# A change to a kernel

A Trainium2 kernel in raw Bass. Each change is traced through the code before it is run; then its result is given, and at the end why.

## The inputs

From the reference program:

~~~python
kernel_name = 'mk_vit_tower_cls_d2_tok_img768_r4_66144b'
~~~

The reference program's inputs, by name, type and shape:

~~~text
x: float32 [32, 3, 64, 64]
cls_tok: float32 [1, 1, 192]
L0_tok_W: float32 [192, 768]
L0_tok_b: float32 [192]
L0_attn_w_qkv: float32 [192, 576]
L0_attn_b_qkv: float32 [576]
L0_attn_w_l: float32 [12, 12]
L0_attn_b_l: float32 [12]
L0_attn_w_w: float32 [12, 12]
L0_attn_b_w: float32 [12]
L0_attn_w_proj: float32 [192, 192]
L0_attn_b_proj: float32 [192]
L0_ffn_norm_scale: float32 [192]
L0_ffn_gate_w: float32 [16, 192]
L0_ffn_gate_b: float32 [16]
L0_ffn_mlp1_w: float32 [16, 768, 192]
L0_ffn_mlp1_b: float32 [16, 768]
L0_ffn_mlp2_w: float32 [16, 192, 384]
L0_ffn_mlp2_b: float32 [16, 192]
L1_attn_Wb: float32 [192, 192]
L1_attn_bb: float32 [192]
L1_attn_Wd: float32 [192, 1]
L1_attn_bd: float32 [1]
L1_attn_Wi: float32 [192, 192]
L1_attn_bi: float32 [192]
L1_attn_gamma: float32 [192]
L1_attn_beta: float32 [192]
L1_ffn_router_w: float32 [192, 8]
L1_ffn_wi: float32 [8, 192, 768]
L1_ffn_wo: float32 [8, 768, 192]
~~~

## The kernel

This version passes the check below. Parts that the changes do not touch are left out, as marked.

~~~python
import math
from contextlib import ExitStack
import concourse.bass as bass
from concourse import mybir
F32 = mybir.dt.float32
F32R = mybir.dt.float32r
BF16 = mybir.dt.bfloat16
I32 = mybir.dt.int32
ALU = mybir.AluOpType
ACT = mybir.ActivationFunctionType
AX_X = mybir.AxisListType.X
IMAGES, PATCHES, DIM = 32, 16, 192
SEQ = PATCHES + 1
TOKENS = IMAGES * SEQ
IMG_TILE = 7
TILE = IMG_TILE * SEQ
NTILES = -(-IMAGES // IMG_TILE)
TILE_IMGS = [min(IMG_TILE, IMAGES - IMG_TILE * i) for i in range(NTILES)]
ROWS = [n * SEQ for n in TILE_IMGS]
HALF = TOKENS // 2
PAD_A = IMAGES // 2 - 2 * IMG_TILE
PAD_B = IMG_TILE - PAD_A
KA, KB = 128, DIM - 128
# ... lines 24 to 27 left out
HROWS = HG * SEQ
HD = HG * HDIM
E0, F0, TOPK = 16, 384, 4
# ... lines 31 to 33 left out
SORTED = [128] * (TOKENS // 128) + [TOKENS % 128]
# ... lines 35 to 44 left out
def layout(blocks):
    at, out = 0, {}
    for name, n in blocks:
        out[name] = (at, n)
        at += n
    return out, at
PK1, PK1_COLS = layout([
    ("ident", 128), ("wqkv_a", 3 * DIM), ("wqkv_b", 3 * DIM), ("bqk", 4), ("wl", 2 * HEADS), ("bl", 2), ("head", HG),
    ("ww", 2 * HEADS), ("delta", SEQ), ("mask", IMG_TILE), ("wp_a", DIM), ("wp_b", DIM), ("bp", DIM)])
# ... lines 54 to 59 stand in the diff
def build(nc, xp, tokw, rows, pk1, pk2, w0, w1, out):
    ctx = ExitStack()
    with ctx:
        def sb(name, shape, dt=F32, stack=ctx):
            return stack.enter_context(nc.sbuf_tensor(name, shape, dt))
# ... lines 65 to 71 stand in the diff
        xw = sb("xw", [128, NTILES, DIM])
        xt = sb("xt", [128, 2, TOKENS])
        stats = sb("stats", [128, NTILES, 6])
        mv = sb("mv", [128, NTILES, 2])
        sd = sb("sd", [128, NTILES])
# ... lines 77 to 81 left out
        gl = sb("gl", [128, NTILES, E0])
        gmax = sb("gmax", [128, NTILES])
        gsum = sb("gsum", [128, NTILES])
        grec = sb("grec", [128, NTILES])
        gexp = sb("gexp", [128, NTILES, E0])
        top8 = sb("top8", [128, NTILES, 8])
        tops = sb("tops", [128, NTILES, 8])
        rest = sb("rest", [128, NTILES, E0])
        same = [sb("same", [128, NTILES, E1])]
        count = sb("count", [128, NTILES])
        comb = sb("comb", [128, NTILES, E0])
        eps_t = sb("eps_t", [128, 1])
        eps2_t = sb("eps2_t", [128, 1])
# ... lines 95 to 101 stand in the diff
        all_ones = sb("all_ones", [128, 128], BF16)
        falling = sb("falling", [128, NTILES, E1])
        falling_in = sb("falling_in", [128, NTILES, E1])
        hot = sb("hot", [128, E1, NTILES], BF16)
        counts = sb("counts", [E1 * NTILES, 128], BF16)
# ... lines 107 to 111 left out
        b1x = sb("b1x", [128, E0 * 6])
        xs = sb("xs", [128, 2, TOKENS], F32R)
        xa_lo = sb("xa_lo", [128, TOKENS], F32R)
# ... lines 115 to 123 left out
        xp_sb = sb("xp_sb", [128, PIXC * TOKENS], stack=early)
        tokw_sb = sb("tokw_sb", [128, PIXC + 1, DIM], stack=early)
        q_sb = sb("q_sb", [128, 2, TOKENS], stack=early)
# ... lines 127 to 129 left out
        k_sb = sb("k_sb", [128, 2, TOKENS], stack=early)
# ... lines 131 to 139 left out
        abd = [sb(f"abd{k}", [128, HEADS, TILE], stack=early) for k in range(3)]
        n = HEADS * TILE
# ... lines 142 to 166 left out
        scan.close()
        late = ExitStack()
        hid_hi = [sb(f"hid_hi{k}", [128, C0, TOKENS], F32R, stack=late) for k in range(2)]
        hid_lo = [sb(f"hid_lo{k}", [128, C0, TOKENS], F32R, stack=late) for k in range(2)]
        w2_hi = [sb(f"w2_hi{k}", [128, 2 * W2C1], F32R, stack=late) for k in range(2)]
# ... lines 172 to 177 stand in the diff
        last = ExitStack()
        sb("under", [128, 15360], stack=last)
        pick = sb("pick", [128, NTILES, TOKENS], F32R, stack=last)
        xcat = sb("xcat", [128, NTILES, 2 * DIM], F32R, stack=last)
        xsrt = sb("xsrt", [128, 3, TOKENS + HALF], F32R, stack=last)
        ysrt = sb("ysrt", [128, 2, TOKENS + HALF], stack=last)
# ... lines 184 to 187 left out
        rows_dram = nc.dram_tensor("rows_dram", (TOKENS, ROW), F32).ap()
        comb_dram = nc.dram_tensor("comb_dram", (E0, TOKENS), F32).ap()
        ps = ctx.enter_context(nc.psum_tensor("ps", [128, 8, 512], F32))
# ... lines 191 to 200 left out
        def rw(name, r=1):
            a, n = RW[name]
            return rows_sb[0:r, a:a + n]
        def tile_cols(i):
            return slice(TILE * i, TILE * i + ROWS[i])
        tokw_in, rows_in, pk1_in, pk2_in, ident_in = (sem(n) for n in ("tokw_in", "rows_in", "pk1_in", "pk2_in", "ident_in"))
        xp_in = [sem(f"xp_in{i}") for i in range(NTILES)]
        cleared = sem("cleared")
        tok_mm, dve_step = sem("tok_mm"), sem("dve_step")
# ... lines 210 to 221 left out
        comb_ready = sem("comb_ready")
        b1_ready, hx_ready, hb_ready = (sem(n) for n in ("b1_ready", "hx_ready", "hb_ready"))
        ct_mm, ct_ready, acc_ready, ot_mm = (sem(n) for n in ("ct_mm", "ct_ready", "acc_ready", "ot_mm"))
# ... lines 225 to 241 left out
        off_ready = sem("off_ready")
        shift4, habs_ready = sem("shift4"), sem("habs_ready")
        stored = sem("stored")
        SORT_BANKS = ((0, 1, 2), (3, 4, 5))
# ... lines 246 to 256 stand in the diff
        HEADS_BANKS = (5, 6, 7, 3, 4)
        ATTEND_BANKS = (0, 1, 2, 3, 4)
        PROJ_BANKS = (5, 6, 7, 0, 1)
        TURN_BANKS = {0: (0, 1, 2, 3, 4), 2: (2, 3, 4, 5, 6), 3: (1, 2, 3, 4, 5), 4: (5, 6, 7, 0, 1)}
# ... lines 261 to 263 left out
        WQ_PARTS = (slice(0, DIM), slice(DIM, 2 * DIM), slice(2 * DIM, 3 * DIM))
        wq_raw = pk1_sb[:, QKV_AT].rearrange("p (c n) -> p c n", c=2)
        GATE_MAX = LIMIT / (1.0 + math.exp(-1.702 * LIMIT))
        LAYERS = [
            dict(E=E0, C=C0, W2=W2C0, dram=w0, s=moe[0]),
# ... lines 269 to 281 left out
        def _(sp):
            tokw_c = tokw.rearrange("p (c d) -> p c d", d=DIM)
            sp.dma_start(tokw_sb[:, 0:EMBED_FIRST, :], tokw_c[:, 0:EMBED_FIRST, :]).then_inc(tokw_in, 16)
            sp.dma_start(tokw_sb[:, EMBED_FIRST:, :], tokw_c[:, EMBED_FIRST:, :]).then_inc(xp_in[0], 16)
            for i in range(1, NTILES):
                cols = slice(PIXC * TILE * i, PIXC * (TILE * i + ROWS[i]))
                sp.dma_start(xp_sb[:, cols], xp[:, cols]).then_inc(xp_in[i], 16)
            sp.dma_start(pk1_sb[:, QKV_AT.start:QKV_TAIL.start], pk1[:, QKV_AT.start:QKV_TAIL.start]).then_inc(qkv_in, 16)
            for half in (slice(0, KB), slice(KB, 128)):
# ... lines 291 to 297 stand in the diff
            for half in (slice(0, KB), slice(KB, 128)):
                sp.dma_start(pk2_sb[half, SPLIT2_TAIL], pk2[0:KB, SPLIT2_TAIL]).then_inc(pk2_in, 16)
            def load1(layer, dram, e, k):
                sp.dma_start(raw1[k][:], dram[bass.ds(e, 1), :, 0:2 * W1C].rearrange("a p c -> (a p) c"))\
                  .then_inc(layer["s"]["raw1"][k], 16)
            def load2(layer, dram, e, k):
                n = layer["W2"]
                sp.dma_start(raw2[k][:, 0:n], dram[bass.ds(e, 1), :, 2 * W1C:2 * W1C + n].rearrange("a p c -> (a p) c"))\
                  .then_inc(layer["s"]["raw2"][k], 16)
            for n, layer in enumerate(LAYERS):
                s = layer["s"]
                for k in range(2):
                    if n:
                        sp.wait_ge(LAYERS[0]["s"]["w1_hi"], 2 * (E0 - 1 + k))
                        sp.wait_ge(LAYERS[0]["s"]["w1_lo"], 2 * (E0 - 1 + k))
                    load1(layer, layer["dram"], k, k)
                    if n:
                        sp.wait_ge(LAYERS[0]["s"]["w2_hi"], E0 - 1 + k)
                        sp.wait_ge(LAYERS[0]["s"]["w2_lo"], 2 * (E0 - 1 + k))
                    load2(layer, layer["dram"], k, k)
                if n == 0:
                    with sp.Fori(0, E0 // 2 - 1) as i:
                        for k in range(2):
                            sp.wait_ge(s["w1_hi"], 4 * i + 2 * k + 2)
                            sp.wait_ge(s["w1_lo"], 4 * i + 2 * k + 2)
                            load1(layer, layer["dram"], 2 * i + 2 + k, k)
                            sp.wait_ge(s["w2_hi"], 2 * i + k + 1)
                            sp.wait_ge(s["w2_lo"], 4 * i + 2 * k + 2)
                            load2(layer, layer["dram"], 2 * i + 2 + k, k)
            for b in range(2, BLOCKS):
                e, k = b, b % 2
                if b == E1:
                    sp.wait_ge(offs_ready, 3)
                    e = sp.value_load(offs[0:1, E1 + 1:E1 + 2], min_val=0, max_val=E1 - 1)
                sp.wait_ge(s["w1_hi"], 2 * b - 2)
                sp.wait_ge(s["w1_lo"], 2 * b - 2)
                load1(LAYERS[1], w1, e, k)
                sp.wait_ge(s["w2_hi"], 2 * b - 2)
                sp.wait_ge(s["w2_lo"], 4 * b - 4)
                load2(LAYERS[1], w1, e, k)
            sp.wait_ge(stored, 16 * len(SORTED))
        @block.scalar
        def _(act):
            a, b = TILE * EMBED_FIRST, TILE * PIXC
            act.dma_start(xp_sb[:, 0:a], xp[:, 0:a]).then_inc(tokw_in, 16)
            act.dma_start(xp_sb[:, a:b], xp[:, a:b]).then_inc(xp_in[0], 16)
            act.dma_start(ident[:], pk1[:, 0:128]).then_inc(ident_in, 16)
            def root(k, i):
                r = ROWS[i]
                act.wait_ge(ln[k]["mean"], i + 1)
                if k == 0 and i == 0:
                    act.wait_ge(cleared, CLEARED)
# ... lines 350 to 395 left out
            def mixed_out(n):
                act.wait_ge(lg_mm, n + 1)
                at = QUARTERS[n]
                act.activation(lg[0:HROWS, at, :], ps[0:HROWS, MIXED_BANKS[n], 0:HALF], ACT.Identity,
                               bias=p1("bl")[0:HROWS, at // 2:at // 2 + 1]).then_inc(lg_ready, 1)
# ... lines 401 to 403 left out
            def spread(i):
                r, ni = ROWS[i], TILE_IMGS[i]
                act.wait_ge(mix_mm, i + 1)
                for b in range(ni):
                    ins = act.activation(abd[i][0:r, :, b * SEQ:(b + 1) * SEQ],
                                         ps[0:r, HEADS_BANKS[i], 0:HEADS * SEQ].rearrange("p (g n) -> p g n", n=SEQ),
                                         ACT.Copy, scale=p1("mask", r)[:, b:b + 1])
                ins.then_inc(abd_act, 1)
# ... lines 412 to 470 left out
            def exps(k, E):
                act.wait_ge(rt[k]["shift"], 1)
                act.activation((comb if k else gexp)[:, :, 0:E], gexp[:, :, 0:E], ACT.Exp).then_inc(rt[k]["exp"], 1)
# ... lines 474 to 542 left out
            exps(0, E0)
            periods(act, E0, period0, 1)
            for hh in range(2):
                act.wait_ge(moe[0]["down"], 6 * E0 - 1 + hh)
                act.activation(acc[:, 0, hh * HALF:(hh + 1) * HALF], ps[:, ACC_BANKS[hh], 0:HALF], ACT.Copy).then_inc(acc_ready, 1)
# ... lines 548 to 566 left out
            for hh in range(2):
                wall_out(ACT.Sigmoid, dec[64 * hh:64 * hh + 64, :], 3, hh).then_inc(dec_ready, 1)
            halves = "p (b t) -> p b t"
            for hh in range(2):
                for c in range(2):
                    bank, a, o = 4 + hh, 64 * c, 64 * hh
# ... lines 573 to 577 left out
            for hh in range(2):
                act.activation(rmat[64 * hh:64 * hh + 64, :, 2, 3, :].rearrange("p t b -> p b t"),
                               ps[0:64, 6 + hh, 0:HALF].rearrange(halves, t=SEQ), ACT.Identity,
# ... lines 581 to 638 left out
            def y_out(b):
                s = moe[1]
                to = 0 if b == 0 else act.value_load(offs[0:1, b:b + 1], min_val=0, max_val=TOKENS)
# ... lines 642 to 644 left out
                act.activation(ysrt[:, 0, bass.ds(to, HALF)], ps[:, Y_BANKS[b % 2][0], 0:HALF], ACT.Copy).then_inc(s["y_act"], 1)
# ... lines 646 to 664 left out
        @block.gpsimd
        def _(pool):
            pool.memset(eps_t[:], EPS).then_inc(cleared, 1)
            pool.memset(eps2_t[:], EPS * EPS).then_inc(cleared, 1)
            pool.memset(hpi_t[:], PI / 2).then_inc(cleared, 1)
# ... lines 670 to 676 stand in the diff
            pool.iota(at_row[:], [[1, TOKENS]], base=0, channel_multiplier=0, allow_small_or_imprecise_dtypes=True)\
                .then_inc(pool_step, 1)
            pool.iota(at_col[:], [[1, 1]], base=0, channel_multiplier=1, allow_small_or_imprecise_dtypes=True)\
                .then_inc(pool_step, 1)
            pool.iota(falling[:], [[0, NTILES], [-1, E1]], base=E1, channel_multiplier=0, allow_small_or_imprecise_dtypes=True)\
                .then_inc(pool_step, 1)
            pool.memset(falling_in[:], -1.0).then_inc(pool_step, 1)
            pool.memset(all_ones[:], 1.0).then_inc(cleared, 1)
            pool.wait_ge(pool_step, 5)
            pool.tensor_copy(falling_in[0:TILE, 0:4, :], falling[0:TILE, 0:4, :]).then_inc(cleared, 1)
            pool.tensor_copy(falling_in[0:ROWS[4], 4, :], falling[0:ROWS[4], 4, :]).then_inc(cleared, 1)
            pool.tensor_scalar(later[:], at_row[:, 0:128], at_col[:], None, ALU.is_gt).then_inc(cleared, 1)
            def low_w1(layer, e, k, pair, reused):
# ... lines 690 to 692 left out
                for n, a in enumerate((0, W1C)):
                    pool.wait_ge(s["w1_hi"], 2 * e + n + 1)
                    pool.tensor_tensor(w1_lo[k][:, a:a + W1C], raw1[k][:, a:a + W1C], w1_hi[k][:, a:a + W1C].bitcast(F32),
                                       ALU.subtract).then_inc(s["w1_lo"], 1)
# ... lines 697 to 699 left out
                pool.tensor_tensor(h[0:r, i, 0:DIM], h[0:r, i, 0:DIM], p1("bp", r), ALU.add).then_inc(hb_ready, 1)
            pool.wait_ge(bv_in, 16)
            for i, r in enumerate(ROWS):
                pool.wait_ge(v_out, i + 1)
                v = v_pad[0:r, i].rearrange("p (q o) (k d) -> p q (o k) d", o=2, k=2)[:, :, 0:4:3, :]
# ... lines 705 to 711 stand in the diff
                pool.dma_start(comb_bc[:, a:b, :], comb_dram[a:b, :].rearrange("e t -> (e t)").partition_broadcast(128)
                               .rearrange("p (e t) -> p e t", t=TOKENS)).then_inc(comb_in[n], 16)
            pool.wait_ge(ln[1]["xn"], NTILES)
            for i, r in enumerate(ROWS):
# ... lines 716 to 723 left out
            pool.memset(xsrt[:, :, TOKENS:].bitcast(F32), 0.0).then_inc(cleared, 1)
# ... lines 725 to 731 left out
            pool.dma_start(hsrt[0:SORTED[n], n, :], rows_dram[128 * n:TOKENS, :]).then_inc(hs_in, 16)
# ... lines 733 to 738 left out
        def _(dve):
            own = [0]
            def mark(ins):
                own[0] += 1
                ins.then_inc(dve_step, 1)
            def then(ins):
                mark(ins)
                dve.wait_ge(dve_step, own[0])
# ... lines 747 to 750 left out
            def normalized(k, src, i):
# ... lines 752 to 755 left out
                dve.tensor_scalar(xn[0:r, i, :], src[0:r, i, 0:DIM], mv[0:r, i, 0:1], rstd[0:r, i:i + 1], ALU.subtract,
                                  ALU.mult).then_inc(s["xn"], 1)
            def low_turned(k, i):
                r, bank, cols = ROWS[i], TURN_BANKS[k][i], tile_cols(i)
                dve.wait_ge(tr[k]["act"], i + 1)
                dve.tensor_tensor(xa_lo[:, cols], ps[:, bank, 0:r], xs[:, 0, cols].bitcast(F32), ALU.subtract)\
                   .then_inc(tr[k]["dve"], 1)
                dve.tensor_tensor(xs[KB:128, 1, cols], ps[0:KB, bank, 128:128 + r], xs[0:KB, 1, cols].bitcast(F32),
                                  ALU.subtract).then_inc(tr[k]["dve"], 1)
# ... lines 765 to 777 left out
            def router():
                s, E, top = rt[0], E0, TOPK
                g, x, c = gl[:], gexp[:], comb[:]
                over = [128, NTILES, E]
                def each(v):
                    return v.unsqueeze(2).to_broadcast(over)
                def normalize(v):
                    then(dve.tensor_reduce(gsum[:], v, AX_X, ALU.add))
                    then(dve.reciprocal(grec[:], gsum[:]))
                def logits():
                    dve.wait_ge(s["mm"], NTILES)
                    bank = ps[:, 3, 0:NTILES * 2 * E].rearrange("p (t a e) -> p t a e", a=2, e=E)
                    for tiles, m in ((slice(0, 4), TILE), (slice(4, 5), ROWS[4])):
                        mark(dve.tensor_reduce(gl[0:m, tiles, :], bank[0:m, tiles].rearrange("p t a e -> p t e a"), AX_X, ALU.add))
                    dve.wait_ge(dve_step, own[0])
                    then(dve.tensor_tensor(g, g, p2("gb").unsqueeze(1).to_broadcast(over), ALU.add))
                    then(dve.tensor_reduce(gmax[:], g, AX_X, ALU.max))
                    dve.tensor_tensor(x, g, each(gmax[:]), ALU.subtract).then_inc(s["shift"], 1)
                def largest():
                    mark(dve.memset(top8[:, :, top:8], 3.0e38))
                    for i in range(NTILES):
                        mark(dve.max(tops[:, i, :], g[:, i, :]))
                    dve.wait_ge(dve_step, own[0])
                    then(dve.tensor_copy(top8[:, :, 0:top], tops[:, :, 0:top]))
                    for i in range(NTILES):
                        mark(dve.match_replace(rest[:, i, :], top8[:, i, :], g[:, i, :], -3.0e38))
                def weights():
                    dve.wait_ge(s["exp"], 1)
# ... lines 806 to 812 stand in the diff
            dve.wait_ge(cleared, CLEARED)
            def embedded(i):
                r = ROWS[i]
                dve.wait_ge(tok_mm, i + 1)
                then(dve.tensor_tensor(h[0:r, i, 0:DIM], ps[0:r, i, 0:DIM], tokw_sb[0:r, PIXC, :], ALU.add))
            def low_wq(n):
                at = WQ_PARTS[n]
                dve.wait_ge(wq_split, n + 1)
                dve.tensor_tensor(wq_lo[:, :, at], wq_raw[:, :, at], wq_hi[:, :, at].bitcast(F32), ALU.subtract).then_inc(wq_low, 1)
# ... lines 822 to 824 left out
            for c in range(2):
                dve.wait_ge(qk_mm, 2 * c + 1)
                dve.tensor_scalar(q_sb[0:HD, c, :].rearrange("p (a b) -> p a b", a=2), ps[0:HD, 4 * c:4 * c + 2, 0:HALF],
                                  p1("bqk")[0:HD, c:c + 1], HDIM ** -0.5, ALU.add, ALU.mult).then_inc(q_ready, 1)
                dve.wait_ge(q_ready, c + 1)
                for g in range(HG):
                    dve.tensor_scalar(qd[0:HD, c, :, g * SEQ:(g + 1) * SEQ], q_sb[0:HD, c, :].rearrange("p (b n) -> p b n", n=SEQ),
                                      p1("head")[0:HD, g:g + 1], None, ALU.mult).then_inc(qd_ready, 1)
            delta = p1("delta", HROWS).unsqueeze(1).to_broadcast([HROWS, 2 * HEADS, SEQ])
            for mix, name in ((lmix, "wl"), (wmix, "ww")):
                dve.tensor_tensor(mix[0:HROWS].rearrange("p a g n -> p (a g) n"),
                                  p1(name, HROWS).unsqueeze(2).to_broadcast([HROWS, 2 * HEADS, SEQ]), delta, ALU.mult)\
                   .then_inc(mixes_ready, 1)
            dve.wait_ge(p2_split, 1)
            dve.tensor_tensor(p2_lo, pk2_sb[:, PK2["wall_a"][0]:PK2_COLS], p2_hi.bitcast(F32), ALU.subtract)\
               .then_inc(p2_split, 1)
            by_image = [HROWS, IMAGES // 2, SEQ]
            def shift(n):
                at = QUARTERS[n]
                x = lg[0:HROWS, at, :].rearrange("p (b m) -> p b m", m=SEQ)
                dve.wait_ge(lg_ready, n + 1)
                then(dve.tensor_reduce(smax[0:HROWS, at, :], x, AX_X, ALU.max))
                dve.tensor_tensor(x, x, smax[0:HROWS, at, :].unsqueeze(2).to_broadcast(by_image), ALU.subtract)\
                   .then_inc(lg_shift, 1)
            def normalize_probs(n):
                at = QUARTERS[n]
                y = prob[0:HROWS, at, :].rearrange("p (b m) -> p b m", m=SEQ)
                dve.wait_ge(exp_ready, n + 1)
                then(dve.tensor_reduce(ssum[0:HROWS, at, :], y, AX_X, ALU.add))
                then(dve.reciprocal(srec[0:HROWS, at, :], ssum[0:HROWS, at, :]))
                dve.tensor_tensor(y, y, srec[0:HROWS, at, :].unsqueeze(2).to_broadcast(by_image), ALU.mult)\
                   .then_inc(prob_ready, 1)
            def spread(i):
# ... lines 858 to 860 left out
                dve.tensor_tensor(abd[i][0:r, :, 0:r].rearrange("p g (b n) -> p g b n", n=SEQ),
                                  ps[0:r, HEADS_BANKS[i], 0:HEADS * SEQ].rearrange("p (g n) -> p g n", n=SEQ).unsqueeze(2)
                                  .to_broadcast(by),
                                  p1("mask", r)[:, 0:ni].unsqueeze(1).unsqueeze(3).to_broadcast(by), ALU.mult)\
# ... lines 865 to 876 left out
            def attended(i):
# ... lines 878 to 883 left out
                dve.scalar_tensor_tensor(xw[0:r, i, :], h[0:r, i, 0:DIM], mv[0:r, i, 0:1], p2("scale", r), ALU.subtract, ALU.mult)\
# ... lines 885 to 903 left out
            low_turned(2, 4)
            b1v = b1x[:].rearrange("p (e j) -> p e j", j=6)
            p2b = p2("b1").rearrange("p (e j) -> p e j", j=6)
            dve.tensor_copy(b1v[:, :, 0:C0], p2b[:, :, 0:C0]).then_inc(b1_ready, 1)
            dve.tensor_scalar(b1v[:, :, C0:6], p2b[:, :, C0:6], 1.0, None, ALU.add).then_inc(b1_ready, 1)
# ... lines 909 to 920 stand in the diff
                    dve.wait_ge(s["gact"], C0 * e + c + 1)
                    if first:
                        dve.wait_ge(bc_mm, 1)
                        g = gact[b][:, c, :].rearrange("p (a b) -> p a b", a=2)
                        dve.scalar_tensor_tensor(g, g, GATE_MAX, ps[:, 2:4, 0:HALF], ALU.min, ALU.mult).then_inc(s["scaled"], 1)
                    else:
                        dve.scalar_tensor_tensor(gact[b][:, c, :], gact[b][:, c, :], GATE_MAX, comb_bc[:, bass.ds(e, 1), :]
                                                 .rearrange("p a t -> p (a t)"), ALU.min, ALU.mult).then_inc(s["scaled"], 1)
# ... lines 929 to 932 left out
                def value(c, e, b):
                    dve.wait_ge(s["scaled"], C0 * e + c + 1)
                    dve.wait_ge(s["clamp"], C0 * e + c + 1)
                    dve.tensor_tensor(lin[b][:, c, :], gact[b][:, c, :], lin[b][:, c, :], ALU.mult).then_inc(s["aval"], 1)
                def low(c, e, b, old):
# ... lines 938 to 940 left out
                    dve.tensor_tensor(hid_lo[0][:, c, :], lin[b][:, c, :], hid_hi[0][:, c, :].bitcast(F32), ALU.subtract)\
                       .then_inc(s["hid_lo"], 1)
                def low_w1_half(n):
                    a, to = n * W1C, moe[0 if has_next else 1]
                    dve.wait_ge(s["up"], 6 * p)
                    dve.wait_ge(to["w1_hi"], (2 * p + 2 if has_next else 2 * (1 - k)) + n + 1)
                    dve.tensor_tensor(w1_lo[1 - k][:, a:a + W1C], raw1[1 - k][:, a:a + W1C],
                                      w1_hi[1 - k][:, a:a + W1C].bitcast(F32), ALU.subtract).then_inc(to["w1_lo"], 1)
                def low_w2_whole(e, b):
# ... lines 950 to 952 left out
                    dve.tensor_tensor(parts[:, :, DIM:256], raw[:, :, KA:DIM], parts[:, :, KA:DIM].bitcast(F32), ALU.subtract)\
                       .then_inc(s["w2_lo"], 1)
                    dve.tensor_tensor(parts[:, :, 256:384], raw[:, :, 0:KA], parts[:, :, 0:KA].bitcast(F32), ALU.subtract)\
# ... lines 956 to 995 left out
            periods(dve, E0, period0, 1)
            for hh in range(2):
                dve.wait_ge(moe[0]["down"], 6 * E0 - 1 + hh)
                dve.tensor_copy(acc[:, 1, hh * HALF:(hh + 1) * HALF], ps[:, ACC_BANKS[2 + hh], 0:HALF]).then_inc(acc_tail, 1)
# ... lines 1000 to 1005 left out
            for n in range(2):
                s, a = moe[1], n * W1C
                dve.wait_ge(s["w1_hi"], 2 + n + 1)
                dve.tensor_tensor(w1_lo[1][:, a:a + W1C], raw1[1][:, a:a + W1C], w1_hi[1][:, a:a + W1C].bitcast(F32),
                                  ALU.subtract).then_inc(s["w1_lo"], 1)
            mark(dve.memset(hs[:, 0:PAD_A], 0.0))
            mark(dve.memset(hs[:, PAD_A + IMAGES // 2:], 0.0))
            def bvec_out(c):
                bank, a = 2 * (c // 2) + 1, 64 * (c % 2)
                dve.wait_ge(wall_mm, bank // 2 + 1)
                mark(dve.tensor_scalar(bvec[64:128, c, :], ps[a:a + 64, bank, 0:HALF], p2("ball")[a:a + 64, c:c + 1], None, ALU.add))
            def square(c):
                dve.wait_ge(bvec_ready, c + 1)
                mark(dve.tensor_tensor(bsq[:, 2 - c, :], bvec[:, c, :], bvec[:, c, :], ALU.mult))
            bvec_out(0)
            bvec_out(1)
            dve.wait_ge(dve_step, own[0])
            square(0)
            square(1)
            dve.wait_ge(dve_step, own[0])
            mark(dve.tensor_tensor(nsq[:], bsq[:, 2, :], bsq[:, 1, :], ALU.add))
            bvec_out(2)
            dve.wait_ge(dve_step, own[0])
            square(2)
            dve.wait_ge(dve_step, own[0])
            dve.scalar_tensor_tensor(nsq[:], nsq[:], 1e-16, bsq[:, 0, :], ALU.max, ALU.add).then_inc(nsq_ready, 1)
            mark(dve.scalar_tensor_tensor(cross[:, 2, :], bvec[:, 0, :], -1.0, bvec[:, 1, :], ALU.mult, ALU.mult))
            dve.wait_ge(norm_ready, 1)
            then(dve.tensor_scalar(turns[:], h_norm[:], 0.5 / PI, MAGIC, ALU.mult, ALU.add))
            then(dve.tensor_scalar(turns[:], turns[:], MAGIC, None, ALU.subtract))
            then(dve.scalar_tensor_tensor(half_ang[:], turns[:], -TWO_PI_HI, h_norm[:], ALU.mult, ALU.add))
            then(dve.scalar_tensor_tensor(half_ang[:], turns[:], -TWO_PI_LO, half_ang[:], ALU.mult, ALU.add))
# ... lines 1038 to 1040 left out
            mark(dve.scalar_tensor_tensor(cos_a[:], sin_h[:], -2.0, sin_h[:], ALU.mult, ALU.mult))
            then(dve.tensor_tensor(sinc[:], sin_h[:], rhalf[:], ALU.mult))
            mark(dve.tensor_tensor(f_sq[:], sinc[:], sinc[:], ALU.mult))
            dve.wait_ge(sin_ready, 2)
            mark(dve.tensor_tensor(g_of[:], sinc[:], cos_h[:], ALU.mult))
            mark(dve.scalar_tensor_tensor(cross[:, 0, :], bvec[:, 1, :], -1.0, bvec[:, 2, :], ALU.mult, ALU.mult))
            mark(dve.tensor_tensor(cross[:, 1, :], bvec[:, 0, :], bvec[:, 2, :], ALU.mult))
            dve.wait_ge(dec_ready, 2)
            dve.wait_ge(dve_step, own[0])
            mark(dve.scalar_tensor_tensor(f_sq[:], f_sq[:], 0.5, dec[:], ALU.mult, ALU.mult))
            mark(dve.tensor_tensor(g_of[:], g_of[:], dec[:], ALU.mult))
            then(dve.scalar_tensor_tensor(cos_a[:], cos_a[:], 1.0, dec[:], ALU.add, ALU.mult))
            by = [128, 3, HALF]
            mark(dve.tensor_tensor(fcross[:], cross[:], f_sq[:].unsqueeze(1).to_broadcast(by), ALU.mult))
            mark(dve.tensor_tensor(gvec[:], bvec[:], g_of[:].unsqueeze(1).to_broadcast(by), ALU.mult))
            then(dve.tensor_tensor(fsq[:], bsq[:], f_sq[:].unsqueeze(1).to_broadcast(by), ALU.mult))
# ... lines 1057 to 1059 left out
            mark(dve.tensor_tensor(entries[:, 0:11:5], by_image(fsq[:]), cos_a[:].rearrange("p (b t) -> p b t", t=SEQ).unsqueeze(1)
                                   .to_broadcast([128, 3, IMAGES // 2, SEQ]), ALU.add))
            for at, parts, op in ((slice(1, 3), slice(0, 2), ALU.subtract), (slice(6, 7), slice(2, 3), ALU.subtract),
                                  (slice(4, 9, 4), slice(0, 2), ALU.add), (slice(9, 10), slice(2, 3), ALU.add)):
                mark(dve.tensor_tensor(entries[:, at], by_image(fcross[:, parts, :]), by_image(gvec[:, parts, :]), op))
# ... lines 1065 to 1069 left out
            for chain in range(2):
                mark(dve.tensor_copy(state(0, chain), rmat[:, 0, :, 3, chain * QI:(chain + 1) * QI]))
            dve.wait_ge(dve_step, own[0])
            for t in range(1, SEQ):
                for chain in range(2):
# ... lines 1075 to 1078 left out
                    dve.tensor_tensor(turn, turn, state(t - 1, chain).unsqueeze(1).to_broadcast([128, 3, 3, QI]), ALU.mult)\
# ... lines 1080 to 1085 left out
            def states_normed(i):
# ... lines 1087 to 1090 left out
                dve.scalar_tensor_tensor(xw[0:r, i, :], ps[0:r, i, 0:DIM], mv[0:r, i, 0:1], p2("gamma", r), ALU.subtract,
                                         ALU.mult).then_inc(t_ready, 1)
# ... lines 1093 to 1132 left out
            each = [128, NTILES, E1]
# ... lines 1134 to 1139 left out
            dve.tensor_tensor(x, g, gmax[:].unsqueeze(2).to_broadcast(each), ALU.subtract).then_inc(rt[1]["shift"], 1)
# ... lines 1141 to 1157 left out
            dve.tensor_copy(place_i[0:TILE], place[0:TILE]).then_inc(row_ready, 1)
# ... lines 1159 to 1164 left out
            def overflow():
                dve.wait_ge(offs_ready, 2)
                more, by, to, which = (over[:, n, :] for n in range(4))
# ... lines 1168 to 1189 left out
            def low_w2_half(b, n):
# ... lines 1191 to 1196 left out
                dve.tensor_tensor(parts[:, :, 256:384], raw[:, :, 0:KA], parts[:, :, 0:KA].bitcast(F32), ALU.subtract)\
                   .then_inc(s["w2_lo"], 1)
            def y_out(b):
                s = moe[1]
                to = 0 if b == 0 else dve.value_load(offs[0:1, b:b + 1], min_val=0, max_val=TOKENS)
# ... lines 1202 to 1204 left out
                dve.tensor_copy(ysrt[:, 1, bass.ds(to, HALF)], ps[:, Y_BANKS[b % 2][1], 0:HALF]).then_inc(s["y_dve"], 1)
            def low_w1_half(b, n):
# ... lines 1207 to 1209 left out
                dve.tensor_tensor(w1_lo[k][:, a:a + W1C], raw1[k][:, a:a + W1C], w1_hi[k][:, a:a + W1C].bitcast(F32),
                                  ALU.subtract).then_inc(s["w1_lo"], 1)
# ... lines 1212 to 1235 left out
            for c, m in enumerate(SORTED):
                dve.wait_ge(ot_mm, NTILES + c + 1)
                dve.scalar_tensor_tensor(o_sb[0:m, c, :], ps[0:m, FINAL_BANKS[c], 0:DIM], hsrt[0:m, c, DIM:DIM + 1],
                                         hsrt[0:m, c, 0:DIM], ALU.mult, ALU.add).then_inc(o_ready, 1)
        @block.tensor
        def _(pe):
            def turned(k, src, i):
                r, b = ROWS[i], TURN_BANKS[k][i]
                pe.transpose(ps[:, b, 0:r], src[0:r, i, 0:128], ident[0:r, 0:r])
                pe.transpose(ps[0:KB, b, 128:128 + r], src[0:r, i, 128:DIM], ident[0:r, 0:r]).then_inc(tr[k]["mm"], 1)
# ... lines 1246 to 1251 left out
            def group(dst, pairs):
                for n, (a, b) in enumerate(pairs):
                    ins = pe.matmul(dst, a, b, start=(n == 0), stop=(n == len(pairs) - 1), skip_group_check=True)
                return ins
            def embed(i):
                r, a = ROWS[i], PIXC * TILE * i
# ... lines 1258 to 1261 left out
                for c in range(PIXC):
                    if i == 0 and c == EMBED_FIRST:
                        pe.wait_ge(xp_in[0], 32)
                    ins = pe.matmul(ps[0:r, i, 0:DIM], xp_sb[:, a + c * r:a + (c + 1) * r], tokw_sb[:, c, :], start=(c == 0),
                                    stop=(c == PIXC - 1), skip_group_check=True)
                ins.then_inc(tok_mm, 1)
            pe.wait_ge(dve_step, 1)
# ... lines 1269 to 1281 left out
            def by_halves(dsts, parts):
                for n, (w, x) in enumerate(parts):
                    for hh in range(2):
                        ins = pe.matmul(dsts[hh], w, x[:, hh * HALF:(hh + 1) * HALF], start=(n == 0), stop=(n == len(parts) - 1),
                                        skip_group_check=True)
                return ins
            def query_key(n, hh):
                w0_ = (n % 2) * DIM + (n // 2) * HD
                w = slice(w0_, w0_ + HD)
                return group(ps[0:HD, 2 * n + hh, 0:HALF], [(p, x[:, hh * HALF:(hh + 1) * HALF]) for p, x in products(
# ... lines 1292 to 1312 left out
            def scores(n):
# ... lines 1314 to 1317 left out
                for b in range(IMAGES // 2):
                    img = ih * (IMAGES // 2) + b
                    ins = pe.matmul(ps[0:HROWS, SCORE_BANKS[n], b * SEQ:(b + 1) * SEQ], qd[0:HD, hf, img, :],
                                    k_sb[0:HD, hf, img * SEQ:(img + 1) * SEQ], start=True, stop=True, skip_group_check=True)
                ins.then_inc(sc_mm, 1)
# ... lines 1323 to 1344 left out
            def attend(i):
# ... lines 1346 to 1350 left out
                for q in range(HEADS // 2):
                    at, c = 32 * (q % 4), 128 * (q // 4)
                    ins = group(ps[at:at + 32, ATTEND_BANKS[i], c:c + r],
                                [(v_pad[0:r, i, g, :], abd[i][0:r, g, 0:r]) for g in (2 * q, 2 * q + 1)])
                ins.then_inc(tr[1]["mm"], 1)
            def project(i):
                r = ROWS[i]
                pe.wait_ge(tr[1]["act"], i + 1)
                group(ps[0:r, PROJ_BANKS[i], 0:DIM], [
                    (xt[0:KA, 0, tile_cols(i)], p1("wp_a")),
                    (xt[0:KB, 1, tile_cols(i)], p1("wp_b", KB))]).then_inc(proj_mm, 1)
            def rms_turned(i):
# ... lines 1363 to 1369 stand in the diff
            mix(0)
            mix(1)
            pe.wait_ge(v_ready, NTILES)
            mix(2)
            attend(0)
# ... lines 1375 to 1390 left out
            def route(name, n, bank, done):
                at_a, at_b = (PK2[name + part][0] - PK2["wall_a"][0] for part in ("_a", "_b"))
                both_a, both_b = (p2_hl[:, :, a:a + n] for a in (at_a, at_b))
                for i, r in enumerate(ROWS):
                    to, cols = ps[0:r, bank, 2 * n * i:2 * n * i + 2 * n], tile_cols(i)
                    pe.matmul(to.rearrange("p (a n) -> p a n", a=2), xa_hi[:, cols], both_a, start=True, stop=False,
                              skip_group_check=True)
                    pe.matmul(to.rearrange("p (a n) -> p a n", a=2), xb_hl[:, cols], both_b, start=False, stop=False,
                              skip_group_check=True)
                    pe.matmul(to[:, 0:n], xa_lo[:, cols], p2_hi[:, at_a:at_a + n], start=False, stop=True, skip_group_check=True)\
                      .then_inc(done, 1)
            route("gate", E0, 3, rt[0]["mm"])
# ... lines 1403 to 1405 left out
            def up0(p, k, j, age):
# ... lines 1407 to 1410 left out
                by_halves([ps[:, 4 + 2 * (j % 2) + hh, 0:HALF] for hh in range(2)], w1_products(w1_hi[k], w1_lo[k], col))\
                    .then_inc(s["up"], 1)
            def down0(e, k, j, last):
                s, c, hh = moe[0], j // 2, j % 2
                cols = slice(hh * HALF, (hh + 1) * HALF)
# ... lines 1416 to 1421 left out
                pe.matmul(ps[:, ACC_BANKS[hh], 0:HALF], main, hi, start=False, stop=False, skip_group_check=True)
                pe.wait_ge(s["w2_lo"], 2 * e + 2)
                pe.matmul(ps[:, ACC_BANKS[hh], 0:HALF], low, hi, start=False, stop=False, skip_group_check=True)
                pe.matmul(ps[:, ACC_BANKS[2 + hh], 0:HALF], tail, hi, start=False, stop=False, skip_group_check=True)
                pe.wait_ge(s["hid_lo"], C0 * e + c + 1)
                pe.matmul(ps[:, ACC_BANKS[hh], 0:HALF], main, lo, start=False, stop=end, skip_group_check=True)
                pe.matmul(ps[:, ACC_BANKS[2 + hh], 0:HALF], tail, lo, start=False, stop=end, skip_group_check=True)\
                  .then_inc(s["down"], 1)
            def combine_rows():
# ... lines 1431 to 1448 stand in the diff
                    pe.wait_ge(s["w1_hi"], 2 * p + 2)
                    pe.wait_ge(s["w1_lo"], 2 * p + 2)
                for j in range(6):
                    if has_up:
                        up0(p, k, j, age)
                    if age > 1:
                        down0(p - 1, 1 - k, j, not has_up)
                    if age == 0 and j == 4:
                        combine_rows()
                    if age == 1 and j == 0:
                        broadcast_first()
                        bias_sums(0)
                if age == 1:
                    pe.wait_ge(s["scaled"], C0)
                    bias_sums(1)
                    for j in range(6):
                        down0(p - 1, 1 - k, j, False)
            periods(pe, E0, period0, 1)
            def summed_turned(i):
                at = ps[0:ROWS[i], OUT_BANKS[i], :]
                pe.wait_ge(acc_ready, 1 if i < 2 else 2)
                pe.wait_ge(acc_tail, 1 if i < 2 else 2)
                pe.transpose(at[:, 0:KA], acc[:, 0, tile_cols(i)], ident[:])
                pe.matmul(at[:, KA:DIM], acc[:, 1, tile_cols(i)], p2("sel"), start=True, stop=True, skip_group_check=True)\
# ... lines 1473 to 1485 left out
            for n in range(4):
                w = slice(2 * n * NBLK, min(2 * n + 2, 7) * NBLK)
                dsts = [ps[0:128, 2 * n + hh, 0:HALF] if n < 3 else ps[0:64, 6 + hh, 0:HALF] for hh in range(2)]
# ... lines 1489 to 1494 left out
            def states_turned(i):
                r, a, b = ROWS[i], tile_cols(i).start, tile_cols(i).stop
                for c in range(3):
                    to = ps[0:r, i, c:DIM:3]
                    if b <= HALF:
                        ins = pe.transpose(to, of_token[0:64, at0 + a:at0 + b, c], ident[0:64, 0:64])
                    elif a >= HALF:
                        ins = pe.transpose(to, of_token[64:128, at0 + a - HALF:at0 + b - HALF, c], ident[64:128, 64:128])
                    else:
                        ins = pe.matmul(to, of_token[0:64, at0 + a:at0 + b, c], ident[0:64, 0:64], start=(c == 0), stop=False,
                                        skip_group_check=True)
                if a < HALF < b:
                    ins.then_inc(ht_first, 1)
                    pe.wait_ge(ht_first, 1)
                    for c in range(3):
                        ins = pe.matmul(ps[0:r, i, c:DIM:3], of_token[64:128, at0 + a - HALF:at0 + b - HALF, c],
                                        ident[64:128, 64:128], start=False, stop=(c == 2), skip_group_check=True)
                ins.then_inc(ht_mm, 1)
# ... lines 1513 to 1524 left out
            flat = hot[0:TILE].rearrange("p e t -> p (e t)")
            pe.wait_ge(hot_ready, 1)
            pe.matmul(ps[0:slots, COUNT_BANK, 0:128], flat, all_ones[0:TILE, :], start=True, stop=True, skip_group_check=True)\
              .then_inc(count_mm, 1)
            pe.matmul(ps[0:128, PLACE_BANK, 0:slots], later[0:TILE, :], flat, start=True, stop=False, skip_group_check=True)
            pe.wait_ge(count_out, 1)
            pe.matmul(ps[0:128, PLACE_BANK, 0:slots], counts[:], later[0:slots, 0:slots], start=False, stop=True,
                      skip_group_check=True).then_inc(place_mm, 1)
            def sort(half):
                for i, r in enumerate(ROWS):
# ... lines 1535 to 1537 left out
                    for c in range(3):
                        ins = pe.matmul(ps[:, SORT_BANKS[half][c], 0:HALF], xcat[0:r, i, 128 * c:128 * c + 128],
                                        pick[0:r, i, half * HALF:(half + 1) * HALF], start=(i == 0), stop=(i == NTILES - 1),
                                        skip_group_check=True)
                ins.then_inc(sort_mm, 1)
            sort(0)
            sort(1)
            def up1(b, j, at):
                s, n, k = moe[1], C1 * b + j, b % 2
                x = [xsrt[:, c, at] for c in range(3)]
# ... lines 1548 to 1553 left out
            def down1(b, c):
                s, k = moe[1], b % 2
                main_at, tail_at = (ps[:, at, 0:HALF] for at in Y_BANKS[k])
# ... lines 1557 to 1566 left out
                pe.matmul(main_at, main, hi, start=begin, stop=False, skip_group_check=True)
                pe.matmul(main_at, low, hi, start=False, stop=False, skip_group_check=True)
                pe.matmul(tail_at, tail, hi, start=begin, stop=False, skip_group_check=True)
                pe.wait_ge(s["hid_lo"], C1 * b + c + 1)
                pe.matmul(main_at, main, lo, start=False, stop=end, skip_group_check=True)
                pe.matmul(tail_at, tail, lo, start=False, stop=end, skip_group_check=True).then_inc(s["down"], 1)
            pe.wait_ge(cleared, CLEARED + 1)
# ... lines 1574 to 1576 left out
            for p in range(BLOCKS + 1):
# ... lines 1578 to 1583 left out
                for j in range(C1):
# ... lines 1585 to 1588 left out
                    if j == 3 and p < BLOCKS - 1:
                        pe.wait_ge(offs_ready, 3 if p == BLOCKS - 2 else 2)
                        to = pe.value_load(offs[0:1, p + 1:p + 2], min_val=0, max_val=TOKENS)
                window = bass.ds(to, HALF)
            pe.wait_ge(moe[1]["y_act"], BLOCKS)
            pe.wait_ge(moe[1]["y_dve"], BLOCKS)
            for c, m in enumerate(SORTED):
                cols = slice(128 * c, 128 * c + m)
                pe.transpose(ps[0:m, FINAL_BANKS[c], 0:128], ysrt[:, 0, cols], ident[:])
                pe.matmul(ps[0:m, FINAL_BANKS[c], 128:DIM], ysrt[:, 1, cols], p2("sel"), start=True, stop=True, skip_group_check=True)\
                  .then_inc(ot_mm, 1)
def lay_out(a):
    import numpy as np
    def ab(w):
        second = np.zeros((128, w.shape[1]), w.dtype)
        second[0:KB] = w[KA:DIM]
# ... lines 1605 to 1607 left out
    def pack(where, cols, parts, n=128):
        out = np.zeros((n, cols), np.float32)
        for name, (at, width) in where.items():
            p = parts[name]
            out[0:p.shape[0], at:at + width] = p
# ... lines 1613 to 1616 left out
    cols = cols.reshape(PIXC, 128, TOKENS).transpose(1, 0, 2)
    xp = np.concatenate([cols[:, :, TILE * i:TILE * i + r].reshape(128, PIXC * r) for i, r in enumerate(ROWS)], axis=1)
    tokw = a["L0_tok_W"].T.reshape(PIXC, 128, DIM).transpose(1, 0, 2).reshape(128, PIXC * DIM)
    tokb = np.zeros((128, DIM), np.float32)
    tokb[0:TILE] = np.broadcast_to(a["L0_tok_b"], (TILE, DIM))
    tokb[0:TILE:SEQ] = a["cls_tok"].reshape(DIM)
    tokw = np.concatenate([tokw, tokb], axis=1)
    bqkv = a["L0_attn_b_qkv"]
    rows = pack(RW, RW_COLS, {
        "ones": np.ones((1, 128), np.float32), "bv": bqkv[None, 2 * DIM:],
        "bw": np.repeat(a["L0_attn_b_w"], SEQ)[None], "b2": a["L0_ffn_mlp2_b"]}, 16)
# ... lines 1628 to 1630 left out
    at = np.arange(HROWS)
# ... lines 1632 to 1677 left out
~~~

## The check

Each version is built for the chip and then run in the instruction-level simulator with its race detector on. The run must end, and the outputs must be finite and agree with the reference within bounds. A version can fail by a data race, a semaphore race, a deadlock, NaN or inf, wrong values, a read of memory that it has not written, or a refusal by the build. The simulator fills memory that was never written with NaN and refuses most reads of bytes that still belong to an earlier tile. The race detector takes semaphore waits and drains, with what follows from them, as order. Queue order serves between TensorE's matmuls and transposes, except in the row-tile case below; on another engine it does not order a compute instruction's write after an earlier compute instruction's read, whatever the distance. It also counts as data races, when nothing orders them, two engines on one PSUM bank and 32-partition quadrant, reads included; two matmuls from different row tiles of one tiling mode into one bank and quadrant; and two Pool instructions in which different Q7 cores both read or both write the same 16 partitions, the cores being counted from each operand's start partition. A wait on an engine's compute instruction covers its earlier compute instructions. Most reads of SBUF or PSUM bytes last written under another tensor's name are refused, padding included.

## Change 1, to the kernel above

~~~diff
--- before.py
+++ after.py
@@ -54,6 +54,8 @@
 PK2, PK2_COLS = layout([
     ("scale", DIM), ("gb", E0), ("b1", E0 * 6), ("ball", 7), ("gamma", DIM), ("beta", DIM), ("sel", NBLK),
     ("wall_a", 7 * NBLK), ("gate_a", E0), ("rout_a", E1), ("wall_b", 7 * NBLK), ("gate_b", E0), ("rout_b", E1)])
+COMB_HL, COMB_EXACT = 80, 96
+COMB_ROWS = COMB_EXACT + E0
 SPLIT2 = 2 * (7 * NBLK + E0 + E1)
 RW, RW_COLS = layout([
     ("ones", 128), ("bv", DIM), ("bw", HEADS * SEQ), ("b2", DIM)])
@@ -65,7 +67,10 @@
         def sem(name):
             return ctx.enter_context(nc.semaphore(name))
         pk2_sb = sb("pk2_sb", [128, PK2_COLS])
-        rows_sb = sb("rows_sb", [16, RW_COLS + KB])
+        rows_sb = sb("rows_sb", [16, RW_COLS])
+        b2_raw = sb("b2_raw", [COMB_HL, DIM])
+        b2_hl = sb("b2_hl", [COMB_HL, 256], F32R)
+        first_hl = sb("first_hl", [COMB_HL, 128], F32R)
         ident = sb("ident", [128, 128])
         h = sb("h", [128, NTILES, ROW])
         xn = sb("xn", [128, NTILES, DIM])
@@ -95,7 +100,7 @@
         hpi_t = sb("hpi_t", [128, 1])
         idle = sb("idle", [1, 4])
         eps_col, half_pi_col = eps_t[:, 0:1], hpi_t[:, 0:1]
-        comb_t = sb("comb_t", [16, TOKENS])
+        comb_parts = sb("comb_parts", [128, NTILES, COMB_ROWS], F32R)
         at_row = sb("at_row", [128, TOKENS])
         at_col = sb("at_col", [128, 1])
         later = sb("later", [128, 128], BF16)
@@ -172,6 +177,8 @@
         lin = [sb("lin0", [128, C0, TOKENS], stack=late)]
         gact = [sb("gact0", [128, C0, TOKENS], stack=late)]
         comb_bc = sb("comb_bc", [128, E0, TOKENS], stack=late)
+        comb_t = sb("comb_t", [E0, TOKENS], stack=late)
+        comb_hl = sb("comb_hl", [COMB_HL, TOKENS], F32R, stack=late)
         lin.append(sb("lin1", [128, C0, TOKENS], stack=late))
         gact.append(sb("gact1", [128, C0, TOKENS], stack=late))
         late.close()
@@ -246,11 +253,12 @@
         COUNT_BANK, PLACE_BANK = 3, 7
         UP_BANKS = (0, 1, 2, 6)
         Y_BANKS = ((4, 5), (3, 7))
+        ROWS_IN = 16 * (2 + COMB_HL // E0)
         FINAL_BANKS = (0, 1, 2, 6, 3)
         ACC_BANKS = (0, 1, 2, 3)
         OUT_BANKS = (4, 5, 6, 7, 0)
         QUARTERS = (0, 2, 1, 3)
-        CLEARED = 13
+        CLEARED = 14
         EMBED_FIRST = 3
         SCORE_BANKS = (5, 6, 7, 0)
         MIXED_BANKS = (1, 2, 3, 4)
@@ -291,7 +299,9 @@
                 sp.dma_start(pk1_sb[half, QKV_TAIL], pk1[0:KB, QKV_TAIL]).then_inc(qkv_in, 16)
             sp.dma_start(pk1_sb[:, QKV_AT.stop:PK1_COLS], pk1[:, QKV_AT.stop:PK1_COLS]).then_inc(pk1_in, 16)
             sp.dma_start(bv_rows[:], rows[0:1, RW["bv"][0]:RW["bv"][0] + DIM].partition_broadcast(128)).then_inc(bv_in, 16)
-            sp.dma_start(rows_sb[:, 0:RW_COLS], rows).then_inc(rows_in, 16)
+            sp.dma_start(rows_sb[:], rows).then_inc(rows_in, 16)
+            for at in range(0, COMB_HL, E0):
+                sp.dma_start(b2_raw[at:at + E0, :], rows[:, RW["b2"][0]:RW["b2"][0] + DIM]).then_inc(rows_in, 16)
             sp.dma_start(wmix[HROWS:HROWS + 1, 0].rearrange("p g n -> p (g n)"),
                          rows[0:1, RW["bw"][0]:RW["bw"][0] + HEADS * SEQ]).then_inc(rows_in, 16)
             sp.dma_start(pk2_sb[:, 0:SPLIT2_TAIL.start], pk2[:, 0:SPLIT2_TAIL.start]).then_inc(pk2_in, 16)
@@ -670,7 +680,8 @@
             pool.memset(h[:], 0.0).then_inc(pool_step, 1)
             pool.wait_ge(pool_step, 1)
             pool.iota(h[:, :, DIM + 1].bitcast(I32), [[TILE, NTILES]], base=0, channel_multiplier=1).then_inc(cleared, 1)
-            pool.memset(rows_sb[:, RW_COLS:], 0.0).then_inc(cleared, 1)
+            pool.memset(b2_hl[:, DIM:].bitcast(F32), 0.0).then_inc(cleared, 1)
+            pool.memset(comb_parts[:].bitcast(F32), 0.0).then_inc(cleared, 1)
             pool.memset(mv[:], 1.0).then_inc(cleared, 1)
             pool.memset(gl[:], 0.0).then_inc(cleared, 1)
             pool.memset(v_pad[:], 0.0).then_inc(cleared, 1)
@@ -705,7 +716,7 @@
                 pool.tensor_tensor(v, v, bv_rows[0:r, :].rearrange("p (q o d) -> p q o d", o=2, d=HDIM), ALU.add).then_inc(v_ready, 1)
             low_w1(LAYERS[0], 0, 0, 0, False)
             low_w1(LAYERS[0], 1, 1, 0, False)
-            pool.wait_ge(ct_ready, 2)
+            pool.wait_ge(ct_ready, 8)
             pool.dma_start(comb_dram[:, :], comb_t[:]).then_inc(comb_out, 16)
             pool.wait_ge(comb_out, 16)
             for n, (a, b) in enumerate(((1, 2), (2, 4), (4, E0))):
@@ -806,7 +817,13 @@
                     dve.wait_ge(dve_step, own[0])
                     then(dve.scalar_tensor_tensor(c, rest[:], -1.0e38, x, ALU.is_le, ALU.mult))
                     normalize(c)
-                    dve.tensor_tensor(c, c, each(grec[:]), ALU.mult).then_inc(comb_ready, 1)
+                    exact = comb_parts[:, :, COMB_EXACT:COMB_ROWS].bitcast(F32)
+                    then(dve.tensor_tensor(exact, c, each(grec[:]), ALU.mult))
+                    mark(dve.tensor_copy(comb_parts[:, :, 0:E0], exact))
+                    mark(dve.tensor_copy(comb_parts[:, :, 64:64 + E0], exact))
+                    dve.wait_ge(dve_step, own[0])
+                    dve.tensor_tensor(comb_parts[:, :, 32:32 + E0], exact, comb_parts[:, :, 0:E0].bitcast(F32), ALU.subtract)\
+                       .then_inc(comb_ready, 1)
                 return logits, largest, weights
             mark(dve.memset(ps[KB:128, 0:7, 128:256], 0.0))
             dve.memset(prob[96:128], 1.0).then_inc(cleared, 1)
@@ -909,12 +926,21 @@
             dve.wait_ge(ln[1]["sd"], 1)
             then(dve.reciprocal(rstd[:], sd[:]))
             dve.scalar_tensor_tensor(xn_off[:], mv[:, :, 0], -1.0, rstd[:], ALU.mult, ALU.mult).then_inc(off_ready, 1)
+            then(dve.memset(first_hl[:].bitcast(F32), 0.0))
+            for at in (0, 32):
+                dve.memset(first_hl[at:at + 1, :].bitcast(F32), 1.0).then_inc(ct_ready, 1)
+            dve.wait_ge(rows_in, ROWS_IN)
+            dve.tensor_copy(b2_hl[:, 0:DIM], b2_raw[:]).then_inc(ct_ready, 1)
+            dve.wait_ge(ct_ready, 3)
+            dve.tensor_tensor(b2_hl[64:COMB_HL, 0:DIM], b2_raw[64:COMB_HL, :], b2_hl[64:COMB_HL, 0:DIM].bitcast(F32), ALU.subtract)\
+               .then_inc(ct_ready, 1)
             logits, largest, weights = router()
             def combine_out():
                 dve.wait_ge(ct_mm, NTILES)
-                dve.tensor_copy(comb_t[:, 0:4 * TILE].rearrange("p (t c) -> p t c", t=4),
-                                ps[0:E0, 0, :].rearrange("p (t c) -> p t c", t=4)[:, :, 0:TILE]).then_inc(ct_ready, 1)
-                dve.tensor_copy(comb_t[:, 4 * TILE:TOKENS], ps[0:E0, 1, 0:ROWS[4]]).then_inc(ct_ready, 1)
+                for a, b, to in ((0, COMB_HL, comb_hl), (COMB_EXACT, COMB_ROWS, comb_t)):
+                    dve.tensor_copy(to[:, 0:4 * TILE].rearrange("p (t c) -> p t c", t=4),
+                                    ps[a:b, 0, :].rearrange("p (t c) -> p t c", t=4)[:, :, 0:TILE]).then_inc(ct_ready, 1)
+                    dve.tensor_copy(to[:, 4 * TILE:TOKENS], ps[a:b, 1, 0:ROWS[4]]).then_inc(ct_ready, 1)
             def period0(p, k, pair, age, has_up, has_next):
                 s = moe[0]
                 def scaled(c, e, b, first=False):
@@ -1363,7 +1389,7 @@
                 pe.wait_ge(t_ready, i + 1)
                 turned(2, xw, i)
             pe.wait_ge(mixes_ready, 2)
-            pe.wait_ge(rows_in, 32)
+            pe.wait_ge(rows_in, ROWS_IN)
             pe.wait_ge(cleared, CLEARED)
             mix_scores(2)
             mix_scores(3)
@@ -1431,18 +1457,17 @@
                 pe.wait_ge(comb_ready, 1)
                 for i, r in enumerate(ROWS):
                     b, c = (0, 128 * i) if i < 4 else (1, 0)
-                    pe.transpose(ps[0:E0, b, c:c + r], comb[0:r, i, :], ident[0:r, 0:r]).then_inc(ct_mm, 1)
+                    pe.transpose(ps[0:COMB_ROWS, b, c:c + r], comb_parts[0:r, i, :].bitcast(F32), ident[0:r, 0:r]).then_inc(ct_mm, 1)
             def broadcast_first():
-                pe.wait_ge(ct_ready, 2)
+                pe.wait_ge(ct_ready, 6)
                 for hh in range(2):
-                    ins = pe.matmul(ps[:, 2 + hh, 0:HALF], rw("ones"), comb_t[0:1, hh * HALF:(hh + 1) * HALF], start=True,
+                    ins = pe.matmul(ps[:, 2 + hh, 0:HALF], first_hl[:], comb_hl[:, hh * HALF:(hh + 1) * HALF], start=True,
                                     stop=True, skip_group_check=True)
                 ins.then_inc(bc_mm, 1)
             def bias_sums(n):
-                a = RW["b2"][0] + 128 * n
                 for hh in range(2):
-                    pe.matmul(ps[:, ACC_BANKS[2 * n + hh], 0:HALF], rows_sb[0:E0, a:a + 128], comb_t[:, hh * HALF:(hh + 1) * HALF],
-                              start=True, stop=False, skip_group_check=True)
+                    pe.matmul(ps[:, ACC_BANKS[2 * n + hh], 0:HALF], b2_hl[:, 128 * n:128 * n + 128],
+                              comb_hl[:, hh * HALF:(hh + 1) * HALF], start=True, stop=False, skip_group_check=True)
             def period0(p, k, pair, age, has_up, has_next):
                 s = moe[0]
                 if has_up:
~~~

### Trace

1. Hunks in order.
 - Constants: `COMB_HL = 80`, `COMB_EXACT = 96`, `COMB_ROWS = 112`.
 - `rows_sb` loses its 64 pad columns. New tiles: `b2_raw`, `b2_hl`, `first_hl`, `comb_parts`.
 - `comb_t` moves into the `late` stack, beside a new `comb_hl`.
 - `ROWS_IN` is new, and `CLEARED` goes from 13 to 14.
 - SP adds five `b2_raw` loads.
 - Pool trades the `rows_sb` pad memset for memsets of `b2_hl` and `comb_parts`. Its wait on `ct_ready` goes from 2 to 8.
 - The router writes its result into three column groups of `comb_parts`, plus the exact one.
 - DVE prepares `first_hl` and `b2_hl`. `combine_out` makes four copies instead of two.
 - PE waits `rows_in` for `ROWS_IN`, transposes 112 rows into banks 0 and 1, waits `ct_ready` for 6, and uses F32R operands in `broadcast_first` and `bias_sums`.

2. `rows_in`. The increments are `rows_sb` 16, then `range(0, 80, 16)` = five loads or 80, then `wmix` 16: 112 in all. `ROWS_IN = 16 * (2 + 5)` = 112. Both DVE and PE wait for the full sum, so no partial count is trusted.

3. `cleared`. Pool gives eps, eps2, hpi (3), the `h` iota (4), `b2_hl` (5), `comb_parts` (6), `mv`, `gl`, `v_pad` (9), `all_ones` (10), `falling_in` twice (12) and `later` (13). DVE's `prob` memset gives 14, which matches `CLEARED`. DVE passes `dve.wait_ge(cleared, CLEARED)` before it writes `comb_parts`, so that write-after-write is ordered.

4. Is every byte that `b2_hl` and `first_hl` offer written? `b2_raw` has 80 loaded rows. `b2_hl[:, 0:DIM]` is copied on all of them and columns 192:256 are zeroed. Rows 64:80 are then overwritten with raw minus rounded, after `dve.wait_ge(ct_ready, 3)`, which covers the copy. `first_hl` is zeroed under `then`, and rows 0 and 32 are set to 1. All bytes have a writer under the right name.

5. Arithmetic. `comb_parts` columns 0:16 are hi, 32:48 lo, 64:80 hi again, 96:112 exact, and the gaps zero. Against `b2_hl` the sum is hi·hi + lo·hi + hi·lo(b2). Rows 16:32 and 48:64 hold b2 data, but they meet zeros. `first_hl` picks row 0 plus row 32, hi plus lo of expert 0. The values are sound.

6. Router order. `exact` is written under `then`, the two copies are marked, `dve.wait_ge(dve_step, own[0])` follows, and then comes the subtraction with `comb_ready`. PE's `comb_ready` wait covers all of it. Both subtraction inputs start at partition 0.

7. Operand legality. The transpose input is `comb_parts[0:r, i, :].bitcast(F32)` with K = 119 or 68 and M = 112. Its columns are 128·i to 128·i + 119 in bank 0 for i < 4, and 0:68 in bank 1, so each stays in one bank. DVE reads PSUM from partitions 0:80 and 96:112. The output at SBUF partition 0 is written lane for lane under its own name. The F32R matmuls have K = 80 and N = 272, below 512.

8. Place of `comb_t` and `comb_hl`. They sit in `late`, over bytes of `early`. DVE writes them after `dve.wait_ge(ct_mm, NTILES)`, and PE's instructions of the attention come before those transposes. The tokens cover 4·119 + 68 = 544, so all of `comb_hl` is written. The permanent tiles grow by 2112 bytes net per partition and `late` by 4352. Several allocations are left out, so the total cannot be formed.

9. `ct_ready`. `first_hl` gives 1 and 2, the `b2_hl` copy 3, and the subtraction 4. In `combine_out` the loop goes first to `(0, COMB_HL, comb_hl)`: bank 0 read gives 5, bank 1 read gives 6. Its second trip is `(COMB_EXACT, COMB_ROWS, comb_t)`: bank 0 partitions 96:112 give 7, bank 1 partitions 96:112 give 8. Pool's wait for 8 covers `comb_t` before `comb_dram` is stored.

10. Is 6 enough for PE? For data it is: `b2_hl`, `first_hl` and `comb_hl` are complete at 6. The question is what PE overwrites next. In period 1, with `age == 1 and j == 0`, PE runs `broadcast_first()` into banks 2 and 3. Then `bias_sums(0)` writes `ps[:, ACC_BANKS[0], 0:HALF]` and `ps[:, ACC_BANKS[1], 0:HALF]`, which are banks 0 and 1 on all 128 partitions, columns 0:272.

11. The copies that bring 7 and 8 read exactly those banks in partitions 96:112, the fourth quadrant. Copy 7 reads columns up to 503 of bank 0, and columns 0:247 plus the start of the third tile lie under the new matmul's output. The old code waited for 2, its last copy. The new wait stops two copies short, and `bias_sums(0)` has no printed wait of its own.

12. Could another wait order it? The waits `s["w1_hi"]` and `s["w1_lo"]` for 2p + 2 = 4 concern weights. The low halves of experts 0 and 1 come from Pool before Pool's own `ct_ready` wait. `up0(1, k, 0, age)` stands in front, and its waits are left out. It reuses banks 4 and 5, so a wait on their last reader is plausible. Only a wait on DVE work issued after `combine_out` would cover copies 7 and 8. The next DVE-related wait in print, `pe.wait_ge(s["scaled"], C0)`, comes after the j loop, too late for `bias_sums(0)`.

13. The memory rule bites twice. PSUM (Trainium skill, "PSUM — Partial Sum Buffer") reports a collision for a TensorE write and a VectorE read in one bank and quadrant, whatever the bytes. Here bytes overlap as well, so the exact coefficients could be replaced by bias sums before `comb_t` takes them. Queue order on PE does nothing for a DVE reader.

14. Remaining places. `bias_sums(1)` writes banks 2 and 3 after `scaled` reaches C0, when DVE has read the broadcast. The broadcast's bank 3 held gate logits, consumed before `comb_ready`. Neither adds a fault.

15. Weighing. Counts, arithmetic, layout and operand rules close. What stays open is the write of banks 0 and 1 by `bias_sums(0)` at `ct_ready` 6 against the reads that end at 7 and 8. The race detector needs only the missing order, not an unlucky moment. The forecast is a data race on PSUM, with a hidden wait in `up0` and the unsummed space as the doubts.

Verdict before the run: it fails with a data race (chance of passing: 14 in 100).

### Result

The version failed with a data race.

~~~text
PsumBankConflict: PSUM bank conflict (core 0): PE WRITE(ps) and the earlier DVE READ(ps) both use PSUM bank 0, partitions 96-127, and nothing orders them: the earlier instruction is DVE instruction #150 and engine PE is only synchronized with DVE instructions through #149.
Prior Instruction I-1549 : DVE TensorCopy out=[dt.float32@comb_t_set:[[544, 16], [1, 476]]] in=[dt.float32@ps_set+393216:[[4096, 16], [128, 4], [1, 119]]]  update:S[ct_ready]++1
Current Instruction I-3148 :  PE Matmult out=[dt.float32@ps_set:[[4096, 128], [1, 272]]] in=[dt.float32r@comb_hl_set:[[544, 80], [1, 272]], dt.float32r@b2_hl_set:[[256, 80], [1, 128]]] start_tensor_calc=True stop_tensor_calc=False tile_size=(128, 128) tile_position=(0, 0) 
~~~

## Trying a fix

Steps 10 to 12 found this fault. DVE #150 is step 11's copy 7 into `comb_t`, which raises `ct_ready` to 7; #149 is the increment to 6 that `broadcast_first` awaits. The bank 0 matmul is from `bias_sums(0)`. PE needs the count 8, which also frees bank 1.

~~~diff
--- before.py
+++ after.py
@@ -1460,5 +1460,5 @@
                     pe.transpose(ps[0:COMB_ROWS, b, c:c + r], comb_parts[0:r, i, :].bitcast(F32), ident[0:r, 0:r]).then_inc(ct_mm, 1)
             def broadcast_first():
-                pe.wait_ge(ct_ready, 6)
+                pe.wait_ge(ct_ready, 8)
                 for hh in range(2):
                     ins = pe.matmul(ps[:, 2 + hh, 0:HALF], first_hl[:], comb_hl[:, hh * HALF:(hh + 1) * HALF], start=True,
~~~

The count 8 covers all four reads of banks 0 and 1 before `broadcast_first` and `bias_sums(0)`. Copies 7 and 8 wait for nothing beyond `ct_mm`, already given, so no deadlock arises. No allocation changes. The remaining doubt is a second fault behind the first, most likely where `comb_t` and `comb_hl`, now in `late`, shift `lin1` and `gact1` against the tiles of `last`. That is a modest risk. Chance of passing: 83 in 100.

The patched version passed the check.

The pass confirms that the count 8 orders the bank 0 conflict; the bank 1 pair, which no message named, gets its order from the same count. The patched version was not run on a chip. The patch cures the fault and keeps the rest of the change. It gives up one overlap: `broadcast_first` needs only 6 for its data and now waits for copies 7 and 8 too. The wait for 8 could stand between it and `bias_sums(0)`.

## Why change 1 failed

The rule comes from the task's check and the PSUM page: a TensorE write and a VectorE read of one bank and 32-partition quadrant need an order, whatever the bytes. Before the change `broadcast_first` waited for 2, the last copy of `combine_out`, and that one wait protected both the data and the banks.

A chip is exposed as well (not run): the PSUM page reports a collision error and wrong read data when the accesses overlap in time, and here the matmul also overwrites columns the copy still reads, so expert weights in `comb_t` could be lost.

The trace in hindsight. The forecast was right, by the right cause. Steps 10 and 11 decided it.

Step 12 is too narrow where it says that only a wait on DVE work issued after `combine_out` would cover copies 7 and 8. A wait on `ct_ready` for 8, or on work that itself follows such a wait, as Pool's does, would cover them too.

Step 12 left open the waits hidden in `up0`. The message settles this: nothing ordered PE after #150. Step 8 could not total the space; the failing version was built and ran as far as this conflict, and the patched version passed with the same allocations, so space was no obstacle.

To carry over. When a consumer's wait is set to a partial count so that it can start on the data it needs, check separately that this count, or another wait, also covers the earlier accesses by other engines, reads included, to each PSUM bank and quadrant which the matmuls behind that wait write.
